# A change to a kernel

A Trainium2 kernel in raw Bass for eight cores. Each change is traced through the code before it is run; then its result is given, and at the end why.

## The reference

~~~python
import numpy as np
import jax
import jax.numpy as jnp
def _softmax(x, axis=-1):
    return jax.nn.softmax(x, axis=axis)
def _gelu(x):
    return jax.nn.gelu(x, approximate=True)
def _silu(x):
    return jax.nn.silu(x)
def _sigmoid(x):
    return jax.nn.sigmoid(x)
def _layernorm(x, axis=-1, eps=1e-5):
    m = jnp.mean(x, axis=axis, keepdims=True)
    v = jnp.var(x, axis=axis, keepdims=True)
    return (x - m) / jnp.sqrt(v + eps)
def _scatter_add(tgt, idx, src, axis=0):
    return tgt.at[idx].add(src)
def _segment_sum(src, seg, n):
    return jax.ops.segment_sum(src, seg, n)
kernel_name = 'mk_seq_preln_d1_jaxref_1024_0b9fb0'
def setup_inputs(seed: int = 0):
    np.random.seed(seed)
    _w = jnp.asarray
    def _L0_attn_setup():
        import jax, jax.numpy as jnp
        import numpy as np
        D_MODEL = 1024
        NUM_HEADS = 16
        HEAD_DIM = D_MODEL // NUM_HEADS
        BATCH = 4
        SEQ = 2048
        def circulant(x, c, b):
            d = c.shape[0]
            y = jnp.fft.irfft(jnp.fft.rfft(x, axis=-1) * jnp.fft.rfft(c), n=d, axis=-1)
            return y + b
        key = jax.random.key(seed)
        ks = jax.random.split(key, 9)
        scale = 1.0 / np.sqrt(D_MODEL)
        inp = {'x': jax.random.normal(ks[0], (BATCH, SEQ, D_MODEL), dtype=jnp.float32), 'wq_c': jax.random.normal(ks[1], (D_MODEL,), dtype=jnp.float32) * scale, 'wq_b': jnp.zeros((D_MODEL,), dtype=jnp.float32), 'wk_c': jax.random.normal(ks[2], (D_MODEL,), dtype=jnp.float32) * scale, 'wk_b': jnp.zeros((D_MODEL,), dtype=jnp.float32), 'wv_c': jax.random.normal(ks[3], (D_MODEL,), dtype=jnp.float32) * scale, 'wv_b': jnp.zeros((D_MODEL,), dtype=jnp.float32), 'wo_c': jax.random.normal(ks[4], (D_MODEL,), dtype=jnp.float32) * scale, 'wo_b': jnp.zeros((D_MODEL,), dtype=jnp.float32)}
        return inp
    _L0_attn_in = _L0_attn_setup()
    def _L0_ffn_setup():
        import jax, jax.numpy as jnp
        import numpy as np
        B, S, D = (1, 2048, 1024)
        E, K, F = (8, 2, 1408)
        NS = 2
        SCALE = 2.5
        def _swiglu_mlp(x, wg, wu, wd):
            return jax.nn.silu(x @ wg) * (x @ wu) @ wd
        key = jax.random.key(seed)
        ks = jax.random.split(key, 8)
        s = 0.02
        return {'hidden_states': jax.random.normal(ks[0], (B, S, D), jnp.float32), 'gate_w': jax.random.normal(ks[1], (E, D), jnp.float32) * s, 'w_gate': jax.random.normal(ks[2], (E, D, F), jnp.float32) * s, 'w_up': jax.random.normal(ks[3], (E, D, F), jnp.float32) * s, 'w_down': jax.random.normal(ks[4], (E, F, D), jnp.float32) * s, 'sw_gate': jax.random.normal(ks[5], (D, F * NS), jnp.float32) * s, 'sw_up': jax.random.normal(ks[6], (D, F * NS), jnp.float32) * s, 'sw_down': jax.random.normal(ks[7], (F * NS, D), jnp.float32) * s}
    _L0_ffn_in = _L0_ffn_setup()
    _d = {
        "L0_attn_x": _L0_attn_in["x"],
        "L0_attn_wq_c": _L0_attn_in["wq_c"],
        "L0_attn_wq_b": _L0_attn_in["wq_b"],
        "L0_attn_wk_c": _L0_attn_in["wk_c"],
        "L0_attn_wk_b": _L0_attn_in["wk_b"],
        "L0_attn_wv_c": _L0_attn_in["wv_c"],
        "L0_attn_wv_b": _L0_attn_in["wv_b"],
        "L0_attn_wo_c": _L0_attn_in["wo_c"],
        "L0_attn_wo_b": _L0_attn_in["wo_b"],
        "L0_ffn_gate_w": _L0_ffn_in["gate_w"],
        "L0_ffn_w_gate": _L0_ffn_in["w_gate"],
        "L0_ffn_w_up": _L0_ffn_in["w_up"],
        "L0_ffn_w_down": _L0_ffn_in["w_down"],
        "L0_ffn_sw_gate": _L0_ffn_in["sw_gate"],
        "L0_ffn_sw_up": _L0_ffn_in["sw_up"],
        "L0_ffn_sw_down": _L0_ffn_in["sw_down"],
    }
    _x0 = _d["L0_attn_x"]
    _d["L0_attn_x"] = jax.random.normal(jax.random.fold_in(jax.random.key(seed), 1), (4, 4096, 1024), dtype=_x0.dtype)
    del _x0
    return _d
def reference(L0_attn_x, L0_attn_wq_c, L0_attn_wq_b, L0_attn_wk_c, L0_attn_wk_b, L0_attn_wv_c, L0_attn_wv_b, L0_attn_wo_c, L0_attn_wo_b, L0_ffn_gate_w, L0_ffn_w_gate, L0_ffn_w_up, L0_ffn_w_down, L0_ffn_sw_gate, L0_ffn_sw_up, L0_ffn_sw_down):
    def _L0_attn_ref(x, wq_c, wq_b, wk_c, wk_b, wv_c, wv_b, wo_c, wo_b):
        import jax, jax.numpy as jnp
        import numpy as np
        D_MODEL = 1024
        NUM_HEADS = 16
        HEAD_DIM = D_MODEL // NUM_HEADS
        BATCH = 4
        SEQ = 2048
        def circulant(x, c, b):
            d = c.shape[0]
            y = jnp.fft.irfft(jnp.fft.rfft(x, axis=-1) * jnp.fft.rfft(c), n=d, axis=-1)
            return y + b
        bs, seq_len, dm = x.shape
        Q = circulant(x, wq_c, wq_b)
        K = circulant(x, wk_c, wk_b)
        V = circulant(x, wv_c, wv_b)
        Q = Q.reshape(bs, seq_len, NUM_HEADS, HEAD_DIM)
        K = K.reshape(bs, seq_len, NUM_HEADS, HEAD_DIM)
        V = V.reshape(bs, seq_len, NUM_HEADS, HEAD_DIM)
        scale = HEAD_DIM ** (-0.5)
        attn_logits = jnp.einsum('bqhd,bkhd->bhqk', Q, K) * scale
        attn_weights = jax.nn.softmax(attn_logits, axis=-1)
        out_heads = jnp.einsum('bhqk,bkhd->bqhd', attn_weights, V)
        out_merge = out_heads.reshape(bs, seq_len, dm)
        out = circulant(out_merge, wo_c, wo_b)
        return out
    def _L0_ffn_ref(hidden_states, gate_w, w_gate, w_up, w_down, sw_gate, sw_up, sw_down):
        import jax, jax.numpy as jnp
        import numpy as np
        B, S, D = (1, 2048, 1024)
        E, K, F = (8, 2, 1408)
        NS = 2
        SCALE = 2.5
        def _swiglu_mlp(x, wg, wu, wd):
            return jax.nn.silu(x @ wg) * (x @ wu) @ wd
        identity = hidden_states
        x = hidden_states.reshape(-1, hidden_states.shape[-1])
        T = x.shape[0]
        logits = x.astype(jnp.float32) @ gate_w.astype(jnp.float32).T
        scores = jax.nn.softmax(logits, axis=-1)
        topk_w, topk_i = jax.lax.top_k(scores, K)
        topk_w = topk_w / (topk_w.sum(-1, keepdims=True) + 1e-20) * SCALE
        combine = jnp.zeros((T, E), jnp.float32).at[jnp.arange(T)[:, None], topk_i].set(topk_w)
        g = jax.nn.silu(jnp.einsum('td,edf->etf', x, w_gate)) * jnp.einsum('td,edf->etf', x, w_up)
        expert_out = jnp.einsum('etf,efd->etd', g, w_down)
        y = jnp.einsum('te,etd->td', combine, expert_out).astype(x.dtype)
        y = y.reshape(identity.shape)
        return y + _swiglu_mlp(identity, sw_gate, sw_up, sw_down)
    x = L0_attn_x
    x = x + _L0_attn_ref(_layernorm(x, axis=-1), L0_attn_wq_c, L0_attn_wq_b, L0_attn_wk_c, L0_attn_wk_b, L0_attn_wv_c, L0_attn_wv_b, L0_attn_wo_c, L0_attn_wo_b)
    x = x + _L0_ffn_ref(_layernorm(x, axis=-1), L0_ffn_gate_w, L0_ffn_w_gate, L0_ffn_w_up, L0_ffn_w_down, L0_ffn_sw_gate, L0_ffn_sw_up, L0_ffn_sw_down)
    return x
~~~

## The kernel

This version passes the check below. Parts that the changes do not touch are left out, as marked.

~~~python
import numpy as np
import ml_dtypes
from contextlib import ExitStack
import concourse.bass as bass
import concourse.mybir as mybir
from concourse.bass_utils import run_bass_kernel_spmd
F32 = mybir.dt.float32
BF16 = mybir.dt.bfloat16
U32 = mybir.dt.uint32
I32 = mybir.dt.int32
AF = mybir.ActivationFunctionType
ALU = mybir.AluOpType
AX = mybir.AxisListType
SEQ, OWN, D = 4096, 2048, 1024
NDT = 8
NH, HD, NPAIR = 16, 64, 8
NTF, NTO = 32, 16
NCH = 4
E, F, FS = 8, 1408, 2816
NFT, NFS = 11, 22
# ... lines 21 to 23 left out
TS = 256
NSUB = TS // 128
NT = (2 * OWN + E * (TS - 1)) // TS
TPE = OWN // TS
TILE = [i // 2 + (i % 2) * ((NT + 1) // 2) for i in range(NT)]
GU_CUT = [(0, 4), (4, 4), (8, 3)]
DN_CUT = [(0, 6), (6, 5)]
NSTEP = NPAIR * NCH
NUNIT = 32 * NSTEP
# ... lines 33 to 38 stand in the diff
        if g < NCH:
            yield g
        yield 4 + g
        yield from range(12 + 4 * g, 16 + 4 * g)
PROJ = list(proj_order())
def fill_jobs():
    for tt in range(4):
        for half in range(2):
# ... lines 47 to 50 left out
    for tt in range(4):
# ... lines 52 to 64 left out
        for pr in range(2):
# ... lines 66 to 70 left out
def fill_value(cc, kind, a=0, b=0):
    return NFILL * cc + FILL_NO[kind, a, b] + 1
def slot_value(cc, kind, a=0, b=0):
    return NPJ + fill_value(cc, kind, a, b)
def paced(costs, units, first, last):
    upto, m, spent, total = [], 0, 0, sum(costs)
# ... lines 77 to 101 left out
    for kind, _, _, k, _ in FILL:
        if kind in BANKED and at < FILL_UPTO[32 * p + kt]:
# ... lines 104 to 106 left out
def build_program():
# ... lines 108 to 121 left out
    swdn_f = nc.dram_tensor("swdn", [4, 128, NFS * 256], F32, kind="ExternalInput").ap()
    swgu = nc.dram_tensor("swgub", [NFS, 128, 2 * NDT * 128], BF16, kind="Internal").ap()
    swdn = nc.dram_tensor("swdnb", [4, 128, NFS * 256], BF16, kind="Internal").ap()
    kd = nc.dram_tensor("kd", [NPAIR, 128, SEQ], BF16, kind="Internal").ap()
# ... lines 126 to 137 stand in the diff
            return En(nc.semaphore(name))
        consts = En(nc.sbuf_tensor("consts", [128, 8], F32))
        C_EPS = consts[:, 0:1]
# ... lines 141 to 143 left out
        identB = En(nc.sbuf_tensor("identB", [128, 128], BF16))
        before = En(nc.sbuf_tensor("before", [128, 128], BF16))
        onesB = En(nc.sbuf_tensor("onesB", [128, 128], BF16))
# ... lines 147 to 153 left out
        region = En(nc.sbuf_tensor("region", [128, E], F32))
        eidx = En(nc.sbuf_tensor("eidx", [128, E], F32))
        ones8 = En(nc.sbuf_tensor("ones8", [128, E], F32))
        tsk = En(nc.sbuf_tensor("tsk", [128, TPE], F32))
        tidx = En(nc.sbuf_tensor("tidx", [128, NT], F32))
        prow = En(nc.sbuf_tensor("prow", [128, NSUB], F32))
        pint = En(nc.sbuf_tensor("pint", [128, 1], I32))
        sel = [En(nc.sbuf_tensor(f"sel{k}", [128, NTO, E], F32)) for k in range(2)]
# ... lines 162 to 168 stand in the diff
        rka = En(nc.sbuf_tensor("rka", [128, NTO, E], F32))
        rkb = En(nc.sbuf_tensor("rkb", [128, NTO, E], F32))
        rm = [En(nc.sbuf_tensor(f"rm{k}", [128, NTO], F32)) for k in range(4)]
        ez = lg
        mask = En(nc.sbuf_tensor("mask", [128, NTO, E], BF16))
# ... lines 174 to 179 stand in the diff
        lnv = En(nc.sbuf_tensor("lnv", [128, NTO], F32))
        rs2 = En(nc.sbuf_tensor("rs2", [128, NTO], F32))
        nm2 = En(nc.sbuf_tensor("nm2", [128, NTO], F32))
        spot = (nc.sbuf_base + 63) // 64 * 64
        def place(name, shape, dt):
            nonlocal spot
            t = nc.alloc_sbuf_tensor_at(name, shape, dt, offset=spot)
            size = 4 if dt == F32 else 2
            for n in shape[1:]:
                size *= n
            spot += size
            return t
# ... lines 192 to 199 left out
        core_end = spot
        xnT = place("xnT", [128, NDT, SEQ], BF16)
        cqp = [place(f"cqp{i}", [128, NDT, 128], BF16) for i in range(2)]
        ckp = [place(f"ckp{i}", [128, NDT, 128], BF16) for i in range(2)]
        cvp = [place(f"cvp{i}", [128, NDT, 128], BF16) for i in range(2)]
        xst_at = spot
        xst = place("xst", [128, 12, D], F32)
# ... lines 207 to 217 stand in the diff
        sprod = place("sprod", [128, NFS, 512], BF16)
        gth = place("gth", [128, 2, 512], BF16)
        ghs = place("ghs", [128, 2, 512], BF16)
        sst_at = spot
        sst = [place(f"sst{i}", [128, 2, 256], F32) for i in range(4)]
        x1c_at = spot
        x1c = place("x1c", [128, 4, D], F32)
        shared_end = spot
        assert spot <= 229344, spot
        egu, edn = [[], []], [[], []]
        spot = core_at
# ... lines 229 to 233 left out
        spot = core_end
        for k, (f0, n) in enumerate(GU_CUT):
            egu[1].append(place(f"egu1{k}", [128, 2, NDT, n * 128], BF16))
        for k, (f0, n) in enumerate(DN_CUT):
            edn[1].append(place(f"edn1{k}", [128, n, D], BF16))
        xeT = [place(f"xeT{i}", [128, NDT, TS], BF16) for i in range(2)]
# ... lines 240 to 252 stand in the diff
        psPb = [psP[i][:].bitcast(BF16) for i in range(2)]
        psOv = psO[:].rearrange("p (h x) -> p h x", x=512)[:, :, 0:260].rearrange(
            "p h (q e) -> p h q e", e=65)
        psT = [psS[i // 2][:, 512 * (i % 2):512 * (i % 2) + 512].bitcast(BF16) for i in range(4)]
        psGU = [psS[i // 2][:, 512 * (i % 2):512 * (i % 2) + 512] for i in range(4)]
        psD = [psO[:, 512 * i:512 * i + 512] for i in range(2)]
        set_up = sem("set_up")
        bias_in, gw_in = sem("bias_in"), sem("gw_in")
        xa_in = [sem(f"xa_in{i}") for i in range(3)]
        var1, rs1_ok, nm1_ok, norm1, tr1 = sem("var1"), sem("rs1_ok"), sem("nm1_ok"), sem("norm1"), sem("tr1")
        xnt_v, xnt_s = sem("xnt_v"), sem("xnt_s")
        v_ones, zero_ok = sem("v_ones"), sem("zero_ok")
        wq_in = [sem(f"wq_in{i}") for i in range(2)]
        wk_in = [sem(f"wk_in{i}") for i in range(2)]
        wv_in = [sem(f"wv_in{i}") for i in range(2)]
        proj, fill, slot_ev = sem("proj"), sem("fill"), sem("slot_ev")
        turned, turn_ev = sem("turned"), sem("turn_ev")
        qk, ex, pv = sem("qk"), sem("ex"), sem("pv")
        o_inv, o_rows = sem("o_inv"), sem("o_rows")
        kv_st = [sem(f"kv_st{i}") for i in range(2)]
        kv_in = [sem(f"kv_in{i}") for i in range(2)]
        sh_cast = sem("sh_cast")
        co_in, bo_in, x_in, bo_add = sem("co_in"), sem("bo_in"), sem("x_in"), sem("bo_add")
# ... lines 276 to 288 stand in the diff
        xtr, xe_ev = sem("xtr"), sem("xe_ev")
# ... lines 290 to 299 stand in the diff
        @blk.gpsimd
        def _(e):
            e.memset(consts[:, 0:1], EPS)
# ... lines 303 to 330 left out
            for i in range(E):
                e.memset(rev8[:, i:i + 1], float(E - i))
                e.memset(region[:, i:i + 1], float(OWN * i))
                e.memset(eidx[:, i:i + 1], float(i))
            for i in range(TPE):
                e.memset(tsk[:, i:i + 1], float(TS * i))
            for i in range(NT):
                e.memset(tidx[:, i:i + 1], float(TILE[i]))
            e.iota(pint[:], pattern=[[0, 1]], base=0, channel_multiplier=1).then_inc(set_up, 1)
            e.dma_start(out=gw_sb[:], in_=gwT.rearrange("(t p) e -> p t e", p=128)).then_inc(gw_in, 16)
            e.wait_ge(norm1, NTF)
            e.memset(zero[:], 0.0).then_inc(zero_ok, 1)
            for p in range(2, NPAIR):
                load_pair(p)
# ... lines 345 to 350 left out
            def add_bo(cc):
                e.wait_ge(x_in, 16 * (cc + 1))
                for tt in range(4):
# ... lines 354 to 359 stand in the diff
                    for k in range(2):
                        e.indirect_dma_start(
                            out=xs, out_offset=bass.IndirectOffsetOnAxis(ap=pos_i[:, 4 * cc + tt, k:k + 1], axis=0),
                            in_=xn2r[:, tt, :], in_offset=None).then_inc(sc_st, 16)
            e.wait_ge(bo_in, 16)
            add_bo(0)
            for cc in range(LAST):
                scatter(cc)
                add_bo(cc + 1)
                for q in range(4):
                    for pr in range(2):
                        k = 2 * q + pr
# ... lines 372 to 378 stand in the diff
                f0, n = GU_CUT[k]
                if i >= 2:
                    e.wait_ge(u_mm, NFT * (i - 2) + f0 + n)
                e.indirect_dma_start(
                    out=egu[i % 2][k][:].rearrange("p a t f -> p (a t f)"), out_offset=None, in_=wgu[k],
                    in_offset=bass.IndirectOffsetOnAxis(ap=widx[:, i:i + 1], axis=0),
                    bounds_check=last_row, oob_is_err=False).then_inc(egu_in[i % 2][k], 16)
            def load_expert_dn(i, k):
                if i >= 2:
                    e.wait_ge(down, 2 * NSUB * (i - 1))
                e.indirect_dma_start(
                    out=edn[i % 2][k][:].rearrange("p f d -> p (f d)"), out_offset=None, in_=wdn[k],
                    in_offset=bass.IndirectOffsetOnAxis(ap=widx[:, i:i + 1], axis=0),
                    bounds_check=last_row, oob_is_err=False).then_inc(edn_in[i % 2][k], 16)
            def load_tokens(i):
                for s in range(NSUB):
# ... lines 395 to 403 stand in the diff
            e.wait_ge(fill, fill_value(LAST, "out", 3, 1))
            for k in range(len(GU_CUT)):
                load_expert_gu(0, k)
# ... lines 407 to 409 left out
            e.wait_ge(tab_ok, 2)
            e.wait_ge(sc_st, 16 * 8 * NCH)
            e.wait_ge(slot_ev, slot_value(LAST, "up", NFS - 1))
            for i in range(4):
                e.wait_ge(sst_st[i], 16 * 2 * LAST)
# ... lines 415 to 419 left out
            e.wait_ge(fill, fill_value(LAST, "down", 2, 1))
            load_expert_dn(1, 1)
            e.wait_ge(acc_st, 16 * NCH)
            load_tokens(2)
            load_tokens(3)
            for i in range(2, NT):
                if 4 <= i + 2 < NT:
# ... lines 427 to 447 stand in the diff
                if g >= 3:
                    e.wait_ge(norm1, 4 * (g - 2))
                e.dma_start(out=xst[:, (4 * g) % 12:(4 * g) % 12 + 4, :],
                            in_=xr[4 * g:4 * g + 4].rearrange("t p d -> p t d")).then_inc(xa_in[g % 3], 16)
            for p in range(NPAIR):
# ... lines 453 to 458 left out
                for k in range(2 * p, 2 * p + 2):
                    e.dma_start(out=xs[1024 * k:1024 * (k + 1)].rearrange("(p r) d -> p (r d)", p=128),
                                in_=zero[:]).then_inc(xs_zero, 16)
# ... lines 462 to 470 left out
            def load_x(cc):
                e.dma_start(out=x1c[:], in_=xr[4 * cc:4 * cc + 4].rearrange("t p d -> p t d")).then_inc(x_in, 16)
# ... lines 473 to 478 left out
            def load_swd(cc, q):
                k = 4 * cc + q
                if k >= 2:
                    e.wait_ge(fill, fill_value((k - 2) // 4, "down", (k - 2) % 4, 1))
# ... lines 483 to 485 left out
                    load_swg(cc, f)
                for q in range(2):
                    load_swd(cc, q)
# ... lines 489 to 495 stand in the diff
                    load_x(cc + 1)
                if kind == "up" and a + NSWG < NFS:
                    load_swg(cc, a + NSWG)
# ... lines 499 to 505 left out
            e.wait_ge(xs_zero, 16 * NZERO)
# ... lines 507 to 513 left out
                    for kind, a, b, _, _ in FILL_ENDS[32 * (n % NPAIR) + kt]:
                        after_job(cc, kind, a, b)
            first_loads(LAST)
# ... lines 517 to 542 stand in the diff
            begun = 0
            def take_bank():
                nonlocal begun
# ... lines 546 to 553 left out
            def project(p, m):
# ... lines 555 to 565 left out
                if j < 4:
                    ins = e.matmul(pj[:], cqp[b][:, dt, :], xnT[:, dt, j * 512:(j + 1) * 512],
                                   start=(dt == 0), stop=(dt == NDT - 1))
                elif j < 12:
                    kc = j - 4
                    ins = e.matmul(pj[:], ckp[b][:, dt, :], xnT[:, dt, kc * 512:(kc + 1) * 512],
                                   start=(dt == 0), stop=(dt == NDT - 1))
                else:
                    kt = j - 12
                    ins = e.matmul(pj[:, 0:128], xnT[:, dt, kt * 128:(kt + 1) * 128], cvp[b][:, dt, :],
                                   start=(dt == 0), stop=(dt == NDT - 1))
                if dt == NDT - 1:
                    ins.then_inc(proj, 1)
# ... lines 579 to 587 left out
            for g in range(NG):
                for t in range(4 * g, 4 * g + 4):
# ... lines 590 to 592 left out
                    for dt in range(NDT):
                        ins = e.transpose(psT[t % 4][:, dt * 128:(dt + 1) * 128],
                                          xnst[:, t % 4, dt * 128:(dt + 1) * 128], identB[:])
                    ins.then_inc(tr1, 1)
# ... lines 597 to 599 left out
            def values(u):
# ... lines 601 to 604 left out
                for h in range(2):
                    for qb in range(4):
                        ins = e.matmul(psO[:, 512 * h + 65 * qb:512 * h + 65 * qb + 65],
# ... lines 608 to 610 left out
                ins.then_inc(pv, 1)
            def turn_rows(n):
# ... lines 613 to 615 left out
                for qb in range(4):
                    ins = e.transpose(psPb[b][:, 128 * qb:128 * qb + 128], orow[:, n % 2, qb, :], identB[:])
                ins.then_inc(turned, 1)
                free_at[b] = (turn_ev, n + 1)
            def fill_step(cc, i, k):
# ... lines 621 to 646 left out
                if kind == "out":
                    q0 = a * 128
                    ins = e.matmul(ps[:], outT[cc % 2][:, k, q0:q0 + 128], co_sb[:, k, b * 512:(b + 1) * 512],
                                   start=(k == 0), stop=(k == 7))
                elif kind == "turn":
                    ins = e.transpose(psPb[bank][:, k * 128:(k + 1) * 128], xn2r[:, a, k * 128:(k + 1) * 128],
                                      identB[:])
                elif kind == "logit":
                    tt, dt = k // 8, k % 8
                    ins = e.matmul(ps[:, tt * 8:tt * 8 + 8], xn2T[:, dt, tt * 128:(tt + 1) * 128],
                                   gw_sb[:, dt, :], start=(dt == 0), stop=(dt == NDT - 1))
                elif kind == "rank":
                    tt = k // 2
                    T = 4 * cc + tt
                    if k == 8:
                        ins = e.matmul(ps[:, 32:40], onesB[:], cum[:, T, :], start=True, stop=True)
                    elif k % 2 == 0:
                        ins = e.matmul(ps[:, tt * 8:tt * 8 + 8], before[:], mask[:, T, :], start=True, stop=False)
                    else:
                        ins = e.matmul(ps[:, tt * 8:tt * 8 + 8], onesB[:], cum[:, T, :], start=False, stop=True)
                elif kind in ("gate", "up"):
                    ins = e.matmul(ps[:], swg[(NFS * cc + a) % NSWG][:, 1 if kind == "up" else 0, k, :], xn2T[:, k, :],
                                   start=(k == 0), stop=(k == 7))
                else:
                    tt, f = k // NFS, k % NFS
# ... lines 672 to 674 left out
                    ins = e.matmul(ps[:, tt * 256:tt * 256 + 256], sprod[:, f, q0:q0 + 128],
# ... lines 676 to 829 left out
        def _(e):
            nstep = 0
            def step(ins):
                nonlocal nstep
                nstep += 1
                ins.then_inc(vstep, 1)
                e.wait_ge(vstep, nstep)
            def wide(ap, like):
                return bass.broadcast_tensor_aps(like, ap)[1]
# ... lines 839 to 871 left out
            for g in range(NG):
                e.wait_ge(xa_in[g % 3], 16 * (g // 3 + 1))
                for t in range(4 * g, 4 * g + 4):
                    for half in range(2):
                        ins = e.bn_stats(st6[:, t % 4, 6 * half:6 * half + 6],
# ... lines 877 to 881 left out
                e.scalar_tensor_tensor(nm1[:, Ts], mv1[:, Ts, 0], -1.0, rs1[:, Ts], ALU.mult,
                                       ALU.mult).then_inc(nm1_ok, 1)
# ... lines 884 to 890 left out
            def normalise(n):
# ... lines 892 to 898 left out
                e.tensor_tensor(orow[:, n % 2].rearrange("p q (h d) -> p h q d", d=64), o, r,
                                ALU.mult).then_inc(o_rows, 1)
            def columns_out(n, bank):
# ... lines 902 to 905 left out
                e.tensor_scalar(outT[c % 2][:, p, :], psPb[bank][:, 0:512],
                                biasT[:, 2 * NDT + p:2 * NDT + p + 1], None, ALU.add).then_inc(turn_ev, 1)
            def route_choose(cc, ps):
# ... lines 909 to 930 left out
                T = 4 * cc + 3
                e.tensor_tensor(cum[:, T + 1, :], cum[:, T, :], mask[:, T, :], ALU.add).then_inc(mask_ok, 1)
                e.tensor_tensor(ez[:, Ts, :], lg[:, Ts, :], per(rm[0]), ALU.subtract).then_inc(logit_ok, 1)
                e.tensor_tensor(rm[3][:, Ts], rm[2][:, Ts], rm[0][:, Ts], ALU.subtract).then_inc(logit_ok, 1)
            def route_place(cc, ps):
# ... lines 936 to 939 left out
                e.tensor_tensor(a, wide(region[:].rearrange("p (o e) -> p o e", o=1), a),
                                ps[:, 0:32].rearrange("p (t e) -> p t e", e=E), ALU.add).then_inc(slot_ev, 1)
# ... lines 942 to 946 left out
                e.tensor_copy(pos_i[:, Ts, 1], posf[1][:, Ts]).then_inc(pos_ok, 1)
            def route_weigh(cc):
                Ts = slice(4 * cc, 4 * cc + 4)
                e.wait_ge(exp_ok, 2 * cc + 2)
                step(e.reduce_sum(rm[1][:, Ts], ez[:, Ts, :], axis=AX.X))
                step(e.scalar_tensor_tensor(rm[1][:, Ts], rm[1][:, Ts], 1e-20, rm[3][:, Ts], ALU.mult, ALU.add))
                step(e.tensor_scalar(rm[1][:, Ts], rm[1][:, Ts], 1.0, None, ALU.add))
# ... lines 954 to 963 stand in the diff
                                     wide(tsk[:].rearrange("p (o k) -> p o k", o=1), tk[:]), ALU.is_gt))
                step(e.reduce_sum(ntile[:], tk[:], axis=AX.X))
# ... lines 966 to 971 stand in the diff
                def per_expert(ap):
                    return wide(ap[:].rearrange("p (o e) -> p o e", o=1), a)
                step(e.tensor_tensor(a, per_expert(upto), per_tile(ti[1]), ALU.is_le))
# ... lines 975 to 978 left out
                step(e.tensor_tensor(ti[0][:, 2:NT], ti[2][:, 2:NT], ti[2][:, 0:NT - 2], ALU.is_equal))
                step(e.scalar_tensor_tensor(ti[4][:, 2:NT], ti[0][:, 2:NT], float(E * 128), ti[4][:, 2:NT],
                                            ALU.mult, ALU.add))
# ... lines 982 to 1014 stand in the diff
                Ts = slice(4 * cc, 4 * cc + 4)
                if kind in BANKED:
# ... lines 1017 to 1019 left out
                if kind == "out":
                    e.wait_ge(bo_add, 4 * cc + a + 1)
                    x1 = x1c[:, a, b * 512:(b + 1) * 512]
                    e.tensor_tensor(x1, x1, ps[:], ALU.add).then_inc(slot_ev, 1)
# ... lines 1024 to 1027 left out
                elif kind == "norm":
                    e.wait_ge(rs_ok, 2 * cc + 2)
                    step(e.scalar_tensor_tensor(nm2[:, Ts], mv[:, Ts, 0], -1.0, rs2[:, Ts], ALU.mult, ALU.mult))
                    if cc >= 1:
# ... lines 1032 to 1038 stand in the diff
                                  psb.rearrange("p (dt c2) -> p dt c2", c2=128)).then_inc(slot_ev, 1)
                elif kind == "logit":
                    route_choose(cc, ps)
# ... lines 1042 to 1045 left out
                elif kind == "gate":
                    e.wait_ge(th_ok, NFS * cc + a + 1)
                    e.scalar_tensor_tensor(ghs[:, a % 2, :], gth[:, a % 2, :], 1.0, ps[:], ALU.add,
                                           ALU.mult).then_inc(slot_ev, 1)
                elif kind == "up":
                    e.wait_ge(slot_ev, slot_value(cc, "gate", a))
                    e.scalar_tensor_tensor(sprod[:, a, :], ghs[:, a % 2, :], 0.5, ps[:], ALU.mult,
                                           ALU.mult).then_inc(slot_ev, 1)
                elif kind == "down":
                    k = 2 * a + b
                    if cc == LAST:
                        x1 = x1c[:, 2 * b:2 * b + 2, 256 * a:256 * a + 256]
                        e.tensor_tensor(x1, x1, ps[:].rearrange("p (t d) -> p t d", d=256), ALU.add).then_inc(slot_ev, 1)
                    else:
                        if cc or k >= 4:
                            e.wait_ge(sst_st[k % 4], 16 * (2 * cc + k // 4))
# ... lines 1062 to 1085 left out
            def token_columns(i):
                for s in range(NSUB):
# ... lines 1088 to 1090 left out
                        e.wait_ge(u_mm, NFT * (i - 1))
                    elif m == 0:
                        for k in range(4):
# ... lines 1094 to 1099 stand in the diff
                for f in range(NFT):
                    j = NFT * i + f
                    if f == 0 and i >= 2:
                        e.wait_ge(down, 2 * NSUB * (i - 1))
                    e.wait_ge(g_silu, j + 1)
                    e.wait_ge(u_mm, j + 1)
                    e.tensor_tensor(eprod[b][:, f, :], egs[:, j % 2, :], psGU[(2 * j + 1) % 4][:, 0:TS],
                                    ALU.mult).then_inc(prod_ev, 1)
                if i + 1 < NT:
                    token_columns(i + 1)
                for s in range(NSUB):
                    r = NSUB * i + s
                    if r >= 4:
                        e.wait_ge(y_st[r % 4], 16 * (r // 4))
# ... lines 1114 to 1128 stand in the diff
    idx = (np.arange(D)[None, :] - np.arange(D)[:, None]) % D
    return np.ascontiguousarray(c[idx])
def _biasT(b):
# ... lines 1132 to 1138 left out
def make_inputs(inputs):
# ... lines 1140 to 1142 left out
    base = {
# ... lines 1144 to 1147 left out
        "bT": np.ascontiguousarray(np.concatenate(
            [_biasT(inputs["L0_attn_wq_b"]), _biasT(inputs["L0_attn_wk_b"]),
             _biasT(inputs["L0_attn_wv_b"]), _biasT(inputs["L0_attn_wo_b"])],
            axis=1)),
# ... lines 1152 to 1182 left out
~~~

## The check

Each version is built for the chip and then run in the instruction-level simulator with its race detector on. The run must end, and the outputs must be finite and agree with the reference within bounds. A version can fail by a data race, a semaphore race, a deadlock, NaN or inf, wrong values, a read of memory that it has not written, or a refusal by the build. The simulator fills memory that was never written with NaN and refuses most reads of bytes that still belong to an earlier tile. The race detector takes semaphore waits and drains, with what follows from them, as order. Queue order serves between TensorE's matmuls and transposes, except in the row-tile case below; on another engine it does not order a compute instruction's write after an earlier compute instruction's read, whatever the distance. It also counts as data races, when nothing orders them, two engines on one PSUM bank and 32-partition quadrant, reads included; two matmuls from different row tiles of one tiling mode into one bank and quadrant; and two Pool instructions in which different Q7 cores both read or both write the same 16 partitions, the cores being counted from each operand's start partition. A wait on an engine's compute instruction covers its earlier compute instructions. Most reads of SBUF or PSUM bytes last written under another tensor's name are refused, padding included.

## Change 1, to the kernel above

~~~diff
--- before.py
+++ after.py
@@ -33,6 +33,7 @@
 NPJ = PJOBS * NPAIR
 TURN_AT = 6
 NXG = 8
+DW = D + 32
 NSWG = 5
 def proj_order():
     for g in range(NG):
@@ -126,12 +127,9 @@
     vd = nc.dram_tensor("vd", [NPAIR, 128, 32 * 130], BF16, kind="Internal").ap()
     qd = nc.dram_tensor("qd", [NPAIR, 128, OWN], BF16, kind="Internal").ap()
     out = nc.dram_tensor("out", [OWN, D], F32, kind="ExternalOutput").ap()
-    accd = nc.dram_tensor("accd", [NCH, 4, 128, D], F32, kind="Internal").ap()
-    xs = nc.dram_tensor("xs", [E * OWN, D], BF16, kind="Internal").ap()
-    yd = nc.dram_tensor("yd", [NT * TS, D], F32, kind="Internal").ap()
+    xs = nc.dram_tensor("xs", [E * OWN, DW], BF16, kind="Internal").ap()
     xr = xf.rearrange("(t p) d -> t p d", p=128)
     outr = out.rearrange("(t p) d -> t p d", p=128)
-    ydr = yd.rearrange("(t p) d -> t p d", p=128)
     with ExitStack() as ctx:
         En = ctx.enter_context
         def sem(name):
@@ -162,7 +160,7 @@
         posf = [En(nc.sbuf_tensor(f"posf{k}", [128, NTO], F32)) for k in range(2)]
         wtok = [En(nc.sbuf_tensor(f"wtok{k}", [128, NTO], F32)) for k in range(2)]
         pos_i = En(nc.sbuf_tensor("pos_i", [128, NTO, 2], U32))
-        ypos_i = En(nc.sbuf_tensor("ypos_i", [128, NTO, 2], U32))
+        tokf = En(nc.sbuf_tensor("tokf", [128, NTO], F32))
         widx = En(nc.sbuf_tensor("widx", [128, NT], U32))
         xidx = En(nc.sbuf_tensor("xidx", [128, NT, NSUB], U32))
         lg = En(nc.sbuf_tensor("lg", [128, NTO, E], F32))
@@ -174,6 +172,12 @@
         cum = En(nc.sbuf_tensor("cum", [128, NTO + 1, E], BF16))
         te = [En(nc.sbuf_tensor(f"te{k}", [128, E], F32)) for k in range(4)]
         tk = En(nc.sbuf_tensor("tk", [128, E, TPE], F32))
+        again = En(nc.sbuf_tensor("again", [128, NT], F32))
+        onehot = En(nc.sbuf_tensor("onehot", [128, NT, E], F32))
+        padf = En(nc.sbuf_tensor("padf", [128, NT, NSUB], F32))
+        wrow8 = En(nc.sbuf_tensor("wrow8", [128, E], F32))
+        wrow = En(nc.sbuf_tensor("wrow", [128, 4], F32))
+        oidx = En(nc.sbuf_tensor("oidx", [128, NXG], U32))
         ti = [En(nc.sbuf_tensor(f"ti{k}", [128, NT], F32)) for k in range(5)]
         st6 = En(nc.sbuf_tensor("st6", [128, 4, 12], F32))
         mv = En(nc.sbuf_tensor("mv", [128, NTO, 2], F32))
@@ -207,11 +211,13 @@
         xnst = place("xnst", [128, 4, D], BF16)
         assert spot <= 229344, spot
         spot = xst_at
-        zero = place("zero", [128, 8 * D], BF16)
+        zero = place("zero", [128, 8 * DW], BF16)
         spot = core_end
         co_sb = place("co_sb", [128, NDT, D], BF16)
         bo_sb = place("bo_sb", [128, D], F32)
-        xn2r = place("xn2r", [128, 4, D], BF16)
+        xn2r = place("xn2r", [128, 4, DW], BF16)
+        row_w = xn2r[:, :, D:D + 16].bitcast(F32)
+        row_t = xn2r[:, :, D + 16:DW].bitcast(F32)
         xn2T = place("xn2T", [128, NDT, 512], BF16)
         swg = [place(f"swg{i}", [128, 2, NDT, 128], BF16) for i in range(NSWG)]
         swd = [place(f"swd{i}", [128, NFS, 256], BF16) for i in range(2)]
@@ -240,13 +246,8 @@
         eprod = [place(f"eprod{i}", [128, NFT, TS], BF16) for i in range(2)]
         egs = place("egs", [128, 2, TS], BF16)
         yst = [place(f"yst{i}", [128, D], F32) for i in range(4)]
-        xg = [place(f"xg{s}", [128, D], BF16) for s in range(NXG)]
-        assert spot - (NXG - 4) * 2 * D <= x1c_at and spot <= shared_end, (spot, x1c_at)
-        assert (NT - 2) % 2 == 1
-        spot = core_end
-        acc = [place(f"acc{i}", [128, D], F32) for i in range(4)]
-        yk = [[place(f"yk{i}{k}", [128, D], F32) for k in range(2)] for i in range(4)]
-        assert spot <= core_end + 67584
+        xg = [place(f"xg{s}", [128, DW], BF16) for s in range(NXG)]
+        assert spot - (NXG - 4) * 2 * DW <= x1c_at and spot <= shared_end, (spot, x1c_at)
         psS = [En(nc.psum_tensor(f"psS{i}", [128, 1024], F32)) for i in range(2)]
         psO = En(nc.psum_tensor("psO", [128, 1024], F32))
         psP = [En(nc.psum_tensor(f"psP{i}", [128, 512], F32)) for i in range(2)]
@@ -276,13 +277,13 @@
         vstep = sem("vstep")
         var_ok, rs_ok, norm2 = sem("var_ok"), sem("rs_ok"), sem("norm2")
         logit_ok, exp_ok, mask_ok = sem("logit_ok"), sem("exp_ok"), sem("mask_ok")
-        pos_ok, sc_st, xs_zero = sem("pos_ok"), sem("sc_st"), sem("xs_zero")
+        pos_ok, w_ok, sc_st, xs_zero = sem("pos_ok"), sem("w_ok"), sem("sc_st"), sem("xs_zero")
         swg_in = [sem(f"swg_in{i}") for i in range(NSWG)]
         swd_in = [sem(f"swd_in{i}") for i in range(2)]
         th_ok = sem("th_ok")
         acc_st = sem("acc_st")
         sst_st = [sem(f"sst_st{i}") for i in range(4)]
-        tab_ok, ypos_ok = sem("tab_ok"), sem("ypos_ok")
+        tab_ok, row_ok = sem("tab_ok"), sem("row_ok")
         egu_in = [[sem(f"egu_in{b}{k}") for k in range(len(GU_CUT))] for b in range(2)]
         edn_in = [[sem(f"edn_in{b}{k}") for k in range(len(DN_CUT))] for b in range(2)]
         xg_in = [sem(f"xg_in{s}") for s in range(NXG)]
@@ -290,10 +291,6 @@
         g_mm, u_mm, g_silu, prod_ev = sem("g_mm"), sem("u_mm"), sem("g_silu"), sem("prod_ev")
         down, y_ev = sem("down"), sem("y_ev")
         y_st = [sem(f"y_st{i}") for i in range(4)]
-        acc_in = [sem(f"acc_in{i}") for i in range(4)]
-        yk_in = [[sem(f"yk_in{i}{k}") for k in range(2)] for i in range(4)]
-        o_add = sem("o_add")
-        o_st = [sem(f"o_st{i}") for i in range(4)]
         NZERO = E * OWN // 1024
         LAST = NCH - 1
         blk = En(nc.Block())
@@ -354,6 +351,7 @@
                     e.tensor_tensor(x1c[:, tt, :], x1c[:, tt, :], bo_sb[:], ALU.add).then_inc(bo_add, 1)
             def scatter(cc):
                 e.wait_ge(pos_ok, cc + 1)
+                e.wait_ge(w_ok, cc + 1)
                 if cc == 0:
                     e.wait_ge(xs_zero, 16 * NZERO)
                 for tt in range(4):
@@ -372,7 +370,7 @@
                         e.wait_ge(slot_ev, slot_value(cc, "down", q, pr))
                         if k == 0:
                             e.wait_ge(acc_st, 16 * (cc + 1))
-                        e.dma_start(out=accd[cc, 2 * pr:2 * pr + 2, :, 256 * q:256 * q + 256].rearrange("t p d -> p t d"),
+                        e.dma_start(out=outr[4 * cc + 2 * pr:4 * cc + 2 * pr + 2, :, 256 * q:256 * q + 256].rearrange("t p d -> p t d"),
                                     in_=sst[k % 4][:], accum_op=ALU.add).then_inc(sst_st[k % 4], 16)
             last_row = e.to_reg(E * 128 - 1)
             def load_expert_gu(i, k):
@@ -395,9 +393,25 @@
                     m = NSUB * i + s
                     if m >= NXG:
                         e.wait_ge(xtr, m - NXG + 1)
+                        e.wait_ge(row_ok, m - NXG + 1)
                     e.indirect_dma_start(
                         out=xg[m % NXG][:], out_offset=None, in_=xs,
                         in_offset=bass.IndirectOffsetOnAxis(ap=xidx[:, i, s:s + 1], axis=0)).then_inc(xg_in[m % NXG], 16)
+            last_token = e.to_reg(OWN - 1)
+            def add_rows(i):
+                if i == 0:
+                    e.wait_ge(acc_st, 16 * NCH)
+                    for k in range(4):
+                        e.wait_ge(sst_st[k], 16 * 2 * LAST)
+                else:
+                    for r in range(NSUB * (i - 1), NSUB * i):
+                        e.wait_ge(y_st[r % 4], 16 * (r // 4 + 1))
+                for r in range(NSUB * i, NSUB * (i + 1)):
+                    e.wait_ge(y_ev, 2 * (r + 1))
+                    e.indirect_dma_start(
+                        out=out, out_offset=bass.IndirectOffsetOnAxis(ap=oidx[:, r % NXG:r % NXG + 1], axis=0),
+                        in_=yst[r % 4][:], in_offset=None, bounds_check=last_token, oob_is_err=False,
+                        compute_op=ALU.add).then_inc(y_st[r % 4], 16)
             scatter(LAST)
             e.wait_ge(tab_ok, 1)
             e.wait_ge(pv, NUNIT)
@@ -427,21 +441,13 @@
                     load_tokens(i + 2)
                 for k in range(len(GU_CUT)):
                     load_expert_gu(i, k)
+                add_rows(i - 2)
                 for k in range(len(DN_CUT)):
                     load_expert_dn(i, k)
-            e.wait_ge(ypos_ok, 1)
-            e.wait_ge(down, 2 * NSUB * (NT - 1))
+            add_rows(NT - 2)
+            add_rows(NT - 1)
             for i in range(4):
                 e.wait_ge(y_st[i], 16 * ((NT * NSUB + 3 - i) // 4))
-            for T in range(NTO):
-                if T >= 4:
-                    e.wait_ge(o_add, T - 3)
-                for k in range(2):
-                    e.indirect_dma_start(
-                        out=yk[T % 4][k][:], out_offset=None, in_=yd,
-                        in_offset=bass.IndirectOffsetOnAxis(ap=ypos_i[:, T, k:k + 1], axis=0)).then_inc(yk_in[T % 4][k], 16)
-            for i in range(4):
-                e.wait_ge(o_st[i], 16 * (NTO // 4))
         @blk.sync
         def _(e):
             for g in range(NG):
@@ -489,7 +495,7 @@
             def after_job(cc, kind, a, b):
                 if kind == "rows" and cc < LAST:
                     e.wait_ge(slot_ev, slot_value(cc, "out", 3, 1))
-                    e.dma_start(out=accd[cc].rearrange("t p d -> p t d"), in_=x1c[:]).then_inc(acc_st, 16)
+                    e.dma_start(out=outr[4 * cc:4 * cc + 4].rearrange("t p d -> p t d"), in_=x1c[:]).then_inc(acc_st, 16)
                 if kind == "wts" and cc < LAST:
                     e.wait_ge(norm2, 4 * (cc + 1))
                     e.wait_ge(acc_st, 16 * (cc + 1))
@@ -517,26 +523,8 @@
             for kind, a, b, _, _ in FILL:
                 after_job(LAST, kind, a, b)
             e.wait_ge(slot_ev, slot_value(LAST, "down", 3, 1))
-            e.dma_start(out=accd[LAST].rearrange("t p d -> p t d"), in_=x1c[:]).then_inc(acc_st, 16)
-            for m in range(NT * NSUB):
-                e.wait_ge(y_ev, 2 * (m + 1))
-                e.dma_start(out=ydr[NSUB * TILE[m // NSUB] + m % NSUB], in_=yst[m % 4][:]).then_inc(y_st[m % 4], 16)
-            def load_acc(T):
-                e.dma_start(out=acc[T % 4][:], in_=accd[T // 4, T % 4]).then_inc(acc_in[T % 4], 16)
-            e.wait_ge(down, 2 * NSUB * (NT - 1))
+            e.dma_start(out=outr[4 * LAST:4 * LAST + 4].rearrange("t p d -> p t d"), in_=x1c[:]).then_inc(acc_st, 16)
             e.wait_ge(acc_st, 16 * NCH)
-            for i in range(4):
-                e.wait_ge(sst_st[i], 16 * 2 * LAST)
-            for T in range(4):
-                load_acc(T)
-            for T in range(NTO):
-                e.wait_ge(o_add, T + 1)
-                e.dma_start(out=outr[T], in_=acc[T % 4][:]).then_inc(o_st[T % 4], 16)
-                if T + 4 < NTO:
-                    e.wait_ge(o_st[T % 4], 16 * (T // 4 + 1))
-                    load_acc(T + 4)
-            for i in range(4):
-                e.wait_ge(o_st[i], 16 * (NTO // 4))
         @blk.tensor
         def _(e):
             free_at = [None, None]
@@ -954,10 +942,19 @@
                 step(e.reciprocal(rm[1][:, Ts], rm[1][:, Ts]))
                 step(e.tensor_scalar(wtok[0][:, Ts], rm[1][:, Ts], 2.5, None, ALU.mult))
                 step(e.tensor_tensor(wtok[1][:, Ts], rm[3][:, Ts], wtok[0][:, Ts], ALU.mult))
+                a, b = rka[:, Ts, :], rkb[:, Ts, :]
+                for k, ap in enumerate((a, b)):
+                    step(e.tensor_tensor(ap, sel[k][:, Ts, :],
+                                         wide(wtok[k][:, Ts].rearrange("p (t o) -> p t o", o=1), a), ALU.mult))
+                if cc == 0:
+                    step(e.tensor_copy(prow[:, 0:1], pint[:]))
+                    for T in range(NTO):
+                        step(e.tensor_scalar(tokf[:, T:T + 1], prow[:, 0:1], float(128 * T), None, ALU.add))
+                step(e.tensor_tensor(row_w, a, b, ALU.add))
+                e.tensor_copy(row_t, wide(tokf[:, Ts].rearrange("p (t o) -> p t o", o=1), a)).then_inc(w_ok, 1)
             def tile_table():
-                cnt, ntile, upto, t0 = te[0], te[1], te[2], te[3]
+                cnt, ntile, upto = te[0], te[1], te[2]
                 a, b = (bo_sb[:, k * NT * E:(k + 1) * NT * E].rearrange("p (i e) -> p i e", e=E) for k in range(2))
-                step(e.tensor_copy(prow[:, 0:1], pint[:]))
                 for s in range(1, NSUB):
                     step(e.tensor_scalar(prow[:, s:s + 1], prow[:, 0:1], float(128 * s), None, ALU.add))
                 step(e.tensor_tensor(tk[:], wide(cnt[:].rearrange("p (e o) -> p e o", o=1), tk[:]),
@@ -966,6 +963,7 @@
                 step(e.tensor_tensor_scan(upto[:], ones8[:], ntile[:], 0.0, ALU.mult, ALU.add))
                 step(e.tensor_scalar(ti[0][:, 0:1], upto[:, 7:8], -1.0, None, ALU.add))
                 step(e.tensor_scalar(ti[1][:], tidx[:], ti[0][:, 0:1], None, ALU.min))
+                step(e.tensor_tensor(again[:], tidx[:], ti[1][:], ALU.is_gt))
                 yield
                 def per_tile(ap):
                     return wide(ap[:].rearrange("p (i o) -> p i o", o=1), a)
@@ -982,33 +980,22 @@
                 e.tensor_copy(widx[:], ti[4][:]).then_inc(tab_ok, 1)
                 yield
                 step(e.tensor_tensor(ti[3][:], ti[1][:], ti[3][:], ALU.subtract))
-                step(e.tensor_tensor(a, per_expert(eidx), per_tile(ti[2]), ALU.is_equal))
-                step(e.tensor_tensor(b, a, per_expert(cnt), ALU.mult))
+                step(e.tensor_tensor(onehot[:], per_expert(eidx), per_tile(ti[2]), ALU.is_equal))
+                step(e.tensor_tensor(b, onehot[:], per_expert(cnt), ALU.mult))
                 e.wait_ge(tab_ok, 1)
                 step(e.reduce_sum(ti[4][:], b, axis=AX.X))
                 step(e.tensor_scalar(ti[4][:], ti[4][:], -1.0, None, ALU.add))
                 step(e.tensor_scalar(ti[3][:], ti[3][:], float(TS), None, ALU.mult))
+                step(e.scalar_tensor_tensor(ti[3][:], again[:], float(OWN), ti[3][:], ALU.mult, ALU.add))
                 yield
                 tis = bo_sb[:, 512:512 + NT * NSUB].rearrange("p (i s) -> p i s", s=NSUB)
                 for s in range(NSUB):
                     step(e.tensor_scalar(tis[:, :, s], ti[3][:], prow[:, s:s + 1], None, ALU.add))
+                    step(e.tensor_tensor(padf[:, :, s], tis[:, :, s], ti[4][:], ALU.is_gt))
                     step(e.tensor_tensor(tis[:, :, s], tis[:, :, s], ti[4][:], ALU.min))
                     step(e.scalar_tensor_tensor(tis[:, :, s], ti[2][:], float(OWN), tis[:, :, s], ALU.mult, ALU.add))
+                step(e.tensor_scalar(padf[:], padf[:], float(OWN), None, ALU.mult))
                 e.tensor_copy(xidx[:], tis).then_inc(tab_ok, 1)
-                yield
-                step(e.tensor_tensor(t0[:], upto[:], ntile[:], ALU.subtract))
-                step(e.tensor_scalar(t0[:], t0[:], float(TS), None, ALU.mult))
-                step(e.tensor_tensor(t0[:], t0[:], region[:], ALU.subtract))
-                yield
-                for k in range(2):
-                    step(e.tensor_tensor(rka[:], sel[k][:], wide(t0[:].rearrange("p (o e) -> p o e", o=1), rka[:]),
-                                         ALU.mult))
-                    step(e.reduce_sum(rm[1][:], rka[:], axis=AX.X))
-                    step(e.tensor_tensor(posf[k][:], posf[k][:], rm[1][:], ALU.add))
-                    ins = e.tensor_copy(ypos_i[:, :, k], posf[k][:])
-                    if k == 1:
-                        ins.then_inc(ypos_ok, 1)
-                    yield
             rest = tile_table()
             def after_job(cc, kind, a, b):
                 nonlocal taken
@@ -1032,7 +1019,7 @@
                         e.wait_ge(sc_st, 16 * 8 * cc)
                     for tt in range(4):
                         T = 4 * cc + tt
-                        e.tensor_scalar(xn2r[:, tt, :], x1c[:, tt, :], rs2[:, T:T + 1], nm2[:, T:T + 1],
+                        e.tensor_scalar(xn2r[:, tt, 0:D], x1c[:, tt, :], rs2[:, T:T + 1], nm2[:, T:T + 1],
                                         ALU.mult, ALU.add).then_inc(norm2, 1)
                 elif kind == "turn":
                     e.tensor_copy(xn2T[:, :, a * 128:(a + 1) * 128],
@@ -1094,6 +1081,11 @@
                             e.wait_ge(sst_st[k], 16 * 2 * LAST)
                     e.tensor_copy(xeT[i % 2][:, :, s * 128:(s + 1) * 128],
                                   psPb[m % 2].rearrange("p (dt c2) -> p dt c2", c2=128)).then_inc(xe_ev, 1)
+                    x = xg[m % NXG]
+                    step(e.tensor_tensor(wrow8[:], x[:, D:D + 16].bitcast(F32), onehot[:, i, :], ALU.mult))
+                    step(e.reduce_sum(wrow[:, m % 4:m % 4 + 1], wrow8[:], axis=AX.X))
+                    e.tensor_tensor(oidx[:, m % NXG:m % NXG + 1], x[:, D + 16:D + 18].bitcast(F32),
+                                    padf[:, i, s:s + 1], ALU.add).then_inc(row_ok, 1)
             token_columns(0)
             for i in range(NT):
                 b = i % 2
@@ -1114,15 +1106,8 @@
                     for half in range(2):
                         n = 2 * r + half
                         e.wait_ge(down, n + 1)
-                        e.tensor_copy(yst[r % 4][:, half * 512:(half + 1) * 512], psD[n % 2]).then_inc(y_ev, 1)
-            for T in range(NTO):
-                e.wait_ge(acc_in[T % 4], 16 * (T // 4 + 1))
-                for k in range(2):
-                    e.wait_ge(yk_in[T % 4][k], 16 * (T // 4 + 1))
-                step(e.scalar_tensor_tensor(acc[T % 4][:], yk[T % 4][0][:], wtok[0][:, T:T + 1], acc[T % 4][:],
-                                            ALU.mult, ALU.add))
-                e.scalar_tensor_tensor(acc[T % 4][:], yk[T % 4][1][:], wtok[1][:, T:T + 1], acc[T % 4][:],
-                                       ALU.mult, ALU.add).then_inc(o_add, 1)
+                        e.tensor_scalar(yst[r % 4][:, half * 512:(half + 1) * 512], psD[n % 2],
+                                        wrow[:, r % 4:r % 4 + 1], None, ALU.mult).then_inc(y_ev, 1)
     return nc
 def _circulant(c):
     c = np.asarray(c, np.float32)
~~~

### Trace

1. The diff, hunk by hunk.
- `DW = D + 32` = 1056.
- `accd`, `yd`, `ydr` go; `xs` rows widen to 1056 bf16.
- `ypos_i` gives way to `tokf`.
- New tensors: `again`, `onehot`, `padf`, `wrow8`, `wrow`, `oidx` (8 slots).
- `zero` and `xn2r` widen; `row_w`, `row_t` are fp32 views of columns 1024..1055.
- `xg` widens; `acc`, `yk` go.
- Semaphores: `w_ok`, `row_ok` come; `ypos_ok`, `acc_in`, `yk_in`, `o_add`, `o_st` go.
- `scatter` waits on `w_ok`; shared-expert sums accumulate into `outr`.
- `load_tokens` waits on `row_ok`; `add_rows` scatters with add; the Pool tail is rewritten.
- Sync writes chunks to `outr`; its tail goes.
- `route_weigh` fills `row_w`, `row_t`; `tile_table` makes `again`, `onehot`, `padf`; the norm job writes `0:D`.
- `token_columns` makes `wrow`, `oidx`; `yst` is scaled by `wrow`; the final DVE loop goes.

2. Placement, in bytes from `core_end`. Shared layout: `co_sb` 0, `bo_sb` 16384, `xn2r` 20480..28928, `xn2T` to 37120, `swg` to 57600, `swd` to 80128, `sprod` to 102656, `gth` to 104704, `ghs` to 106752, `sst` to 114944, `x1c` to 131328. Expert layout: `egu1` to 45056, `edn1` to 67584, `xeT` to 75776, `eprod` to 87040, `egs` to 88064, `yst` to 104448, `xg` to 121344. The assertion asks 121344 - 8448 = 112896 <= 114944, and 121344 <= 131328. Both hold. The total against 229344 needs tensors that are left out; growth is about 1.3 KB.

3. Does a shifted overlap lose its wait? `xg[0]` (104448..106560) now covers the end of `gth` as well as `ghs`; `slot_value(LAST, "up", NFS - 1)` follows the last gate read. `xg[1..3]` lie in `sst`, covered by `sst_st` at `16 * 2 * LAST`. `xg[4]` (112896..115008) crosses from `sst[3]` into 64 bytes of `x1c`; tile 2 is loaded after `e.wait_ge(acc_st, 16 * NCH)`. The second cut of `edn[1]` starts at 57344 and now takes the last 256 bytes of `swg[4]`; its wait on `("down", 2, 1)` comes after all gate and up matmuls on PE. `zero` ends at 77824 + 16896 = 94720, still meeting the same `swd[1]` and `sprod`.

4. Are all row bytes written before `scatter` reads `xn2r[:, tt, :]`? Norm writes 0:1024. `row_w` covers 1024..1039 as 8 fp32, `row_t` 1040..1055 as 8 fp32. Both have shape [128, 4, 8], with even bf16 offsets and slot strides, hence 4-byte alignment, under the name `xn2r`. The `row_w` add is a `step`; `row_t` increments `w_ok`, awaited with `pos_ok`. For chunk 1 the overwrite follows the norm job's `sc_st` wait of 128, earlier on the same engine.

5. Could the new `w_ok` wait block Pool? `scatter(cc)` precedes `add_bo(cc + 1)`, whose `x_in` comes from `load_x(cc + 1)` after the "wts" job. The printed route chain for chunk cc waits on nothing Pool issues after that scatter. No cycle appears.

6. Values. `sel[0]*wtok[0] + sel[1]*wtok[1]` gives one weight per expert; `onehot[:, i, :]` picks the tile's expert, so `wrow` is right for each gathered row. `tokf[:, T]` is 128T + p, matching `outr[4*cc+tt]`. The `rka`, `rkb` reuse is on DVE, with steps around it. `prow[:, 0:1]` now comes from chunk 0, ahead of `tile_table`.

7. Padding. For an expert with count 300 and its second tile, offsets are 256..511 and `ti[4]` = 299. Offsets above 299 set `padf` to 2048, and the clamped source row repeats row 299. Their index is at least 2048, above `last_token` = 2047, so `bounds_check` drops them. A surplus tile adds 2048 to `ti[3]`; every offset exceeds count - 1, so all its rows drop. This closes the repeated-index hazard of accumulating scatters: within one expert each token appears once.

8. Additions into `out`. The Trainium skill's DMA page says an accumulate reads its destination and writes later, and that another write between is lost unless the earlier semaphore is awaited. Do base writes finish first? Chunk sums wait on `acc_st` at `k == 0`; `add_rows(0)` waits `acc_st` 64 and each `sst_st` 96. `add_rows(i)` waits `y_st` for both rows of i-1, so tiles chain. Rows 2i and 2i+1 fly together but hold different tokens of one expert. No shared bytes remain.

9. `yst`. Row 4 waits `y_st[0]` >= 16, the add of row 0; row 44 waits 176, the eleventh add. Pool waits `y_ev` >= 2(r+1) before each add. Final waits are 12, 12, 11, 11 times 16 for 46 rows. These match.

10. `oidx` has 8 slots. In trip i, `token_columns(i+1)` writes m = 2i+2+s, displacing r = 2i-6+s. DVE has in trip i-1 waited for row (2i-2+s) - 4 = 2i-6+s. At i = 3, m = 8 and row 4's wait covered row 0. The margin is zero, yet it closes.

11. `wrow` has 4 slots. Row m overwrites m-4, read by the `yst` scaling in trip i-1 on DVE. Queue order would not serve, but the `step` on `wrow8` waits on a later DVE instruction, covering that read before `reduce_sum` writes. `wrow8` is protected by the following step. The operands are legal: one PSUM input and an SBUF fp32 scalar.

12. `xg` reads by DVE. PE transposes after the gather and `xtr` releases DVE; the exact waits in `token_columns` are left out, but `psPb` comes from those transposes. Reloading row m waits `xtr` and `row_ok` at m-7; `row_ok` sits on the last DVE reader.

13. Pool progress. At i = 2: tokens of tile 4 need `row_ok` 2, met by `token_columns(0)`; gu loads need `u_mm` 11; `add_rows(0)` needs tile 0's `y_ev`; dn(2) needs `down` 4, which precedes that y anyway. Tile 0's y needs tokens of tile 1 and weights 0, already issued. At i = 22, `add_rows(20)` needs `y_st` from tile 18 on the DVE side, already issued. The last two adds follow the loop. No cycle.

14. `tile_table` ends with fewer yields. The lines that advance `rest` are left out. `tab_ok` still reaches 1 and 2 at the index copies, and `onehot`, `padf` precede the second in stepped DVE order.

15. Weighing: nothing printed fails. The riskiest access is the accumulating scatter through `oidx`; `y_st` waits and `padf` with `bounds_check` close it. Residual risk lies in the hidden advance of `rest` and the unsummed SBUF total. The forecast is a pass.

Verdict before the run: it passes the check (chance of passing: 80 in 100).

### Result

The version produced NaN or inf.

~~~text
NonfiniteError: xn2r_66 has 1 nan elements, 0.0007398200757575758%
~~~

## Trying a fix

The message counts 1 NaN in `xn2r_66`; 0.00073982% is 1/135168, and 128 * 1056 = 135168, one widened slice `xn2r[:, tt, :]`. `scatter` reads that slice as bf16. `row_w` put fp32 weights there through `.bitcast(F32)`, so each weight's low 16 mantissa bits form a bf16 element of their own. Patterns with all eight exponent bits set and a nonzero fraction are NaN: 254 of 65536, or about one among the 256 selected weights of a slice. The weight itself is finite. The fp32 `row_w` add set this off. Tokens below 2048 leave low halves in multiples of 0x2000, never all exponent bits, so `row_t` is safe. Every stored weight half must be a finite bf16 number: a rounded value and its residual fit the same 16 columns and keep precision.

~~~diff
--- before.py
+++ after.py
@@ -217,5 +217,5 @@
         bo_sb = place("bo_sb", [128, D], F32)
         xn2r = place("xn2r", [128, 4, DW], BF16)
-        row_w = xn2r[:, :, D:D + 16].bitcast(F32)
+        row_w = xn2r[:, :, D:D + 16]
         row_t = xn2r[:, :, D + 16:DW].bitcast(F32)
         xn2T = place("xn2T", [128, NDT, 512], BF16)
@@ -951,5 +951,7 @@
                     for T in range(NTO):
                         step(e.tensor_scalar(tokf[:, T:T + 1], prow[:, 0:1], float(128 * T), None, ALU.add))
-                step(e.tensor_tensor(row_w, a, b, ALU.add))
+                step(e.tensor_tensor(a, a, b, ALU.add))
+                step(e.tensor_copy(row_w[:, :, 0:E], a))
+                step(e.tensor_tensor(row_w[:, :, E:2 * E], a, row_w[:, :, 0:E], ALU.subtract))
                 e.tensor_copy(row_t, wide(tokf[:, Ts].rearrange("p (t o) -> p t o", o=1), a)).then_inc(w_ok, 1)
             def tile_table():
@@ -1083,5 +1085,6 @@
                                   psPb[m % 2].rearrange("p (dt c2) -> p dt c2", c2=128)).then_inc(xe_ev, 1)
                     x = xg[m % NXG]
-                    step(e.tensor_tensor(wrow8[:], x[:, D:D + 16].bitcast(F32), onehot[:, i, :], ALU.mult))
+                    step(e.tensor_tensor(wrow8[:], x[:, D:D + E], x[:, D + E:D + 2 * E], ALU.add))
+                    step(e.tensor_tensor(wrow8[:], wrow8[:], onehot[:, i, :], ALU.mult))
                     step(e.reduce_sum(wrow[:, m % 4:m % 4 + 1], wrow8[:], axis=AX.X))
                     e.tensor_tensor(oidx[:, m % NXG:m % NXG + 1], x[:, D + 16:D + 18].bitcast(F32),
~~~

All 16 weight columns become ordinary bf16 values: the rounded weight and a small finite residual. Their fp32 sum restores about 16 significant bits before `onehot` selects the expert. Each new instruction is a `step`, so the DVE order is closed; no tensor grows and the `w_ok` and `row_ok` counts stay. What remains is a fault that the early stop hid, chiefly in the accumulating scatters into `out`, in `oidx`, or in the left-out advance of `rest`. Chance of passing: 77 in 100.

The patched version passed the check.

The pass confirms that finite bf16 words in the 16 weight columns satisfy the check; the patched version was not run on a chip. The patch cures the fault for the check. The cause's "keep precision" is too strong: a rounded value and its residual hold about 16 significant bits of an fp32's 24, and the patch gives up the rest. The hidden fault that the forecast allowed for did not show.

## Why change 1 failed

The deciding rule comes from the check and the message: NaN on the way fails, judged in the dtype of the access. Before the change the scattered rows held only normalised bf16 values; the weights stayed fp32 in `wtok` until the final loop. For a chip the repair only satisfies the checker: source and `xs` are both bf16, and the Trainium skill's DMA page makes a plain copy a memcpy, so the bits would arrive intact.

On a chip. Only the checker objects to this; by the code and the pages no harm to the result on a chip follows (not run).

The trace in hindsight. Step 4 asked too little. It tested "Are all row bytes written" and found "even bf16 offsets and slot strides, hence 4-byte alignment, under the name `xn2r`", so it settled presence, order and alignment. It assumed that bytes written through an fp32 view stay harmless when read through the bf16 one. The printed code shows both views: `place("xn2r", [128, 4, DW], BF16)` with `.bitcast(F32)` for the writes, and the plain `xn2r[:, tt, :]` for the scatter into a BF16 `xs`. Splitting an arbitrary fp32 weight into halves would have shown what the second view can hold. The patched version keeps the bitcast for `row_t` and passed, so the bitcast alone is not the fault; the values behind it decide.

Step 15's "nothing printed fails" falls with it. Step 3 has a small slip: `xg[1..3]` do not lie wholly in `sst`, since `xg[1]` starts at 106560 and `ghs` ends at 106752. The `slot_value(LAST, "up", NFS - 1)` wait covers those 192 bytes too.

To carry over. When a change packs fp32 values into a bf16 tile through a bitcast and a later instruction reads that tile as bf16, take each half-word as a bf16 number and ask whether it can be NaN or inf under a check that rejects these on the way.
